# A change to a kernel

A Trainium2 kernel in raw Bass. Each change is traced through the code before it is run; then its result is given, and at the end why.

## The inputs

From the reference program:

~~~python
kernel_name = 'mk_cond_resid_d4_seqx_r4_0da226'
~~~

The reference program's inputs, by name, type and shape:

~~~text
x: float32 [2, 1024, 256]
cond_64: float32 [2, 64]
fside_16xSxS_0: float32 [16, 1024, 1024]
mask_BxS_bf1: bool [2, 1024]
mask_BxS_bk0: bool [2, 1024]
L0_cond_g_norm: float32 [256]
L0_cond_Wq: float32 [256, 1024]
L0_cond_Wkv: float32 [256, 128]
L0_cond_q_scale: float32 [64]
L0_cond_k_scale: float32 [64]
L0_cond_null_attn_bias: float32 [16]
L0_cond_w0: float32 [1, 256]
L0_cond_b0: float32 [256]
L0_cond_g0: float32 [256]
L0_cond_w1: float32 [256, 256]
L0_cond_b1: float32 [256]
L0_cond_g1: float32 [256]
L0_cond_w2: float32 [256, 16]
L0_cond_b2: float32 [16]
L0_cond_Wout: float32 [1024, 256]
L0_cond_g_out: float32 [256]
L1_cond_g_in: float32 [256]
L1_cond_null_attn_bias: float32 [16]
L1_cond_Wq: float32 [256, 1024]
L1_cond_Wkv: float32 [256, 128]
L1_cond_Wo: float32 [1024, 256]
L1_cond_g_out: float32 [256]
L2_cond_wt: float32 [8, 256]
L2_cond_wg: float32 [8, 64]
L2_cond_w_gate: float32 [8, 256, 128]
L2_cond_w_up: float32 [8, 256, 128]
L2_cond_w_down: float32 [8, 128, 256]
L2_cond_sw_gate: float32 [256, 256]
L2_cond_sw_up: float32 [256, 256]
L2_cond_sw_down: float32 [256, 256]
L3_cond_wt: float32 [8, 256]
L3_cond_wg: float32 [8, 64]
L3_cond_w_gate: float32 [8, 256, 128]
L3_cond_w_up: float32 [8, 256, 128]
L3_cond_w_down: float32 [8, 128, 256]
L3_cond_sw_gate: float32 [256, 256]
L3_cond_sw_up: float32 [256, 256]
L3_cond_sw_down: float32 [256, 256]
~~~

## The kernel

This version passes the check below. Parts that the changes do not touch are left out, as marked.

~~~python
import concourse.bass as bass
from concourse import mybir
from contextlib import ExitStack
F32 = mybir.dt.float32
F16 = mybir.dt.float16
I32 = mybir.dt.int32
U8 = mybir.dt.uint8
ALU = mybir.AluOpType
ACT = mybir.ActivationFunctionType
AX = mybir.AxisListType.X
P = 128
B, S, D = 2, 1024, 256
H, DH = 16, 64
INNER = H * DH
TILES = S // P
KC = D // P
HU = 4
HG = H // HU
UNITS = HG * B
STEPS = 2 * TILES
UW = HU * DH
E, M = 8, 128
SM = 256
G = 64
CHUNK = 4
CHUNKS = B * TILES // CHUNK
EB = E + SM // M
WS = 256.0
BIG = 60000.0
NEG = -1.0e30
EPS = 1e-5
TAB = S + P
class Plan:
    def __init__(self):
        self.steps = STEPS * UNITS * HU
        self.groups = []
        self.first_group = []
        for n in range(self.steps):
            self.first_group.append(len(self.groups))
            nk = self.tile(n) + 1
            for j in range(0, nk, 4):
                self.groups.append((n, j, min(4, nk - j)))
        self.first_group.append(len(self.groups))
    def tile(self, n):
        return (n // (UNITS * HU)) % TILES
    def layer(self, n):
        return n // (UNITS * HU * TILES)
    def unit(self, n):
        return n // HU
    def of(self, n):
        return range(self.first_group[n], self.first_group[n + 1])
    def at(self, n):
        return list(self.of(n)) if 0 <= n < self.steps else []
    def groups_done(self, n):
        return self.first_group[n + 1]
def model(nc, a, out):
    plan = Plan()
    N = plan.steps
    ctx = ExitStack()
    with ctx:
        def sb(name, shape, dt=F32):
            return ctx.enter_context(nc.sbuf_tensor(name, shape, dt))
        def pb(name, shape):
            return ctx.enter_context(nc.psum_tensor(name, shape, F32))
        def sem(name):
            return ctx.enter_context(nc.semaphore(name))
        table = nc.dram_tensor("rel_table", (H, P, TAB + P), F32).ap()
        x = sb("x", [P, B * TILES, D])
        bias = sb("bias", [P, 2, HU, S])
        moe_w = sb("moe_w", [P, 7680])
        wq = [sb(f"wq{i}", [P, 2, KC, INNER], F16) for i in range(2)]
        wkv = [sb(f"wkv{i}", [P, 2, KC, 2 * DH], F16) for i in range(2)]
        wo = [sb(f"wo{i}", [P, 2, INNER // P, D], F16) for i in range(2)]
        stage = sb("stage", [P, 2, 2048])
        k_a = [sb(f"k_a{i}", [P, B, S], F16) for i in range(2)]
        k_b = [sb(f"k_b{i}", [P, B, S], F16) for i in range(2)]
# ... lines 77 to 83 left out
        xt = sb("xt", [P, 2, 2, B, KC, P], F16)
        xn = sb("xn", [P, B, D])
# ... lines 86 to 106 left out
        ot_hi = sb("ot_hi", [P, UW], F16)
        ot_lo = sb("ot_lo", [P, UW], F16)
# ... lines 109 to 134 left out
        rel_f = sb("rel_f", [P, TILES])
        r_st = sb("r_st", [P, TILES, 6])
        r_mv = sb("r_mv", [P, TILES, 2])
        r_rs = sb("r_rs", [P, TILES])
        rh = moe_w[:, 0:2048].rearrange("p (k n) -> p k n", k=TILES)
        re = moe_w[:, 2048:4096].rearrange("p (k n) -> p k n", k=TILES)
        rht = moe_w[:, 4096:6144].rearrange("p (c k n) -> p c k n", c=KC, k=TILES)
        rvec = moe_w[:, 6144:7424].rearrange("p (v n) -> p v n", v=5)
        tab = moe_w[0:H, 0:TAB]
        wt_n = sb("wt_n", [E, 2, D])
        wg_n = sb("wg_n", [E, 2, G])
        cond_n = sb("cond_n", [B, G])
        wt_s = sb("wt_s", [P, 2, 2, KC, E], F16)
        wt_f = sb("wt_f", [P, 2, KC, E])
        wg_t = sb("wg_t", [G, 2, E])
        cond_t = sb("cond_t", [G, B])
        cond_b = p_lo[0:G, 0, :].bitcast(F32).rearrange("p (b n) -> p b n", b=B)
        lg_half = sb("lg_half", [P, 2, B, E])
        place = sb("place", [P, E])
# ... lines 154 to 163 left out
        def moe_view(layer, hl, off, n):
            base = 2 * off_base[off]
            size = off_size[off]
            return moe_h[layer][:, base + hl * size: base + hl * size + n]
# ... lines 168 to 175 left out
        aux = pb("aux", [P, 512])
        def heads(t, e):
            return t.rearrange("p (c e q) -> p e c q", e=2, q=P)[:, e]
        def free_banks(n):
            return 0 <= n < N - 4 and all(plan.tile(i) < TILES // 2 for i in range(n + 1, n + 4))
        def banks(n):
            if free_banks(n):
                return sc[1][:, 512:1024] if n % HU == 0 else aux, sc[n % 2][:, 512:1024]
            return aux, aux
        def sems(part, names):
            return {name: sem(part + "_" + name) for name in names.split()}
        setup = sems("setup", """mhalf ident rel kn0 place ones penalty big nss nrinv nkd nt nka nkb
                    mt cb lg lgh stats rstd z tanh h pt t mm tab""")
        s = sems("attn", """scores bias biased probs
                    pt p_hi p_lo pv
                    q_proj q_ss q_nd q_na q_t q_hi q_lo q_dup q_null null
                    x_st x_rs xn xt xt_hi xt_lo kv kv_act kv_r kv_d kv_v k_dup kt k_hi k_lo
                    d_null p_null denom r_den o_null o_raw o_n ot ot_hi ot_lo y y_s y_acc
                    y_st y_rs y_n x_new""")
        f = sems("moe", """xt xt_hi xt_lo logit shifted exp comb gu tenth leaky h h_hi h_lo down y out""")
        job_done = sem("job_done")
        dve_chain = sem("dve_chain")
        pool_chain = sem("pool_chain")
        table_in = [sem(f"table_in{i}") for i in range(HG)]
        table_rest = [sem(f"table_rest{i}") for i in range(HG)]
        s_bias = [sem(f"bias_in{i}") for i in range(2)]
        s_stage = [sem(f"stage_in{i}") for i in range(2)]
        s_in = {name: sem("in_" + name) for name in ("x", "rel", "w1", "w2", "head", "mask", "moe")}
        def bcast(ap, n):
            return bass.AP(ap.tensor, ap.offset, [[0, P], [1, n]])
        def flat(t):
            names_ = {3: "p a b -> p (a b)", 4: "p a b c -> p (a b c)"}
            return t.rearrange(names_[len(t.shape)]) if len(t.shape) > 2 else t
        jobs = []
        for i, pre in ((0, "L0_cond_"), (1, "L1_cond_")):
            w_o = a[pre + ("Wout" if i == 0 else "Wo")]
            jobs.append(([(a[pre + "Wkv"].rearrange("(k p) n -> p k n", p=P), 0, (KC, 2 * DH))],
                         [(flat(wkv[i][:, 0]), flat(wkv[i][:, 1]), 0, 256)], i, 2 * DH))
            jobs.append(([(a[pre + "Wq"].rearrange("(k p) n -> p k n", p=P), 0, (KC, INNER))],
                         [(flat(wq[i][:, 0]), flat(wq[i][:, 1]), 0, 2048)], i, INNER))
# ... lines 216 to 218 left out
            def ends(name):
                return moe_view(i, 0, name, sizes[name]), moe_view(i, 1, name, sizes[name])
# ... lines 221 to 231 left out
        PIECE = 256
        pieces = []
        job_end = []
# ... lines 235 to 247 left out
        def kv_acts(T):
            return 5 * min(T + 1, TILES) + 3 * max(0, T + 1 - TILES)
        def load_at(jn):
            return 4 * (jn - 3) + 1 + (TILES * HG // 2 if jn >= 6 else 0)
        def y_adds(u):
            T, at_ = divmod(u, UNITS)
            return T * (UNITS - B) + max(0, at_ - B + 1)
        def load_job(eng, jn):
            if jn >= 2:
                eng.wait_ge(job_done, job_end[jn - 2])
            for src, at_, (c, n_) in jobs[jn][0]:
                eng.dma_start(stage[:, jn % 2, at_:at_ + c * n_].rearrange("p (c n) -> p c n", c=c),
                              src).then_inc(s_stage[jn % 2], 16)
        def write_table(eng, hg, last):
            j0, j1 = (S - P, TAB) if last else (0, S - P)
            dst = bass.AP(table.tensor, hg * HU * P * (TAB + P) + j0,
                          [[P * (TAB + P), HU], [TAB + P + 1, P], [1, j1 - j0]])
            eng.dma_start(dst, tab[hg * HU:(hg + 1) * HU, j0:j1].unsqueeze(1).to_broadcast([HU, P, j1 - j0]))\
                .then_inc((table_in if last else table_rest)[hg], 16)
        def load_bias(eng, g):
            step, hg = g // HG, g % HG
            layer, t = step // TILES, step % TILES
            w = P * (t + 1)
            if g >= 2:
                eng.wait_ge(s["biased"], UNITS // HG * HU * (g - 1))
            if layer == 0:
                if step == 0:
                    eng.wait_ge(table_in[hg], 16)
                if step == 1:
                    eng.wait_ge(table_rest[hg], 16)
                src = table[hg * HU:(hg + 1) * HU, :, (TILES - 1 - t) * P + P - 1:TILES * P + P - 1]\
                    .rearrange("h p j -> p h j")
            else:
                src = a["fside_16xSxS_0"][hg * HU:(hg + 1) * HU, t * P:(t + 1) * P, 0:w]\
                    .rearrange("h p j -> p h j")
            eng.dma_start(bias[:, g % 2, :, 0:w], src).then_inc(s_bias[g % 2], 16)
        HEAD_LOADS = 13
        NU = N // HU
        U0 = NU // 2
        STEP_N = UNITS * HU
        FIRST, LAST = -20, N + 8
        TABLE_AT = {-17: 4, -15: 5, -14: 6, -10: 7, -8: 8}
        block = ctx.enter_context(nc.Block())
        @block.sync
        def _(sp):
            load_job(sp, 0)
            load_job(sp, 1)
            sp.dma_start(w1_sb[:, :, :], a["L0_cond_w1"].rearrange("(k p) n -> p k n", p=P)).then_inc(s_in["w1"], 16)
            sp.dma_start(w2_sb[:, :, :], a["L0_cond_w2"].rearrange("(k p) n -> p k n", p=P)).then_inc(s_in["w2"], 16)
            sp.dma_start(b2_sb[:, :], a["L0_cond_b2"].rearrange("(h a) -> h a", a=1)).then_inc(s_in["w2"], 16)
            load_job(sp, 2)
            sp.wait_ge(setup["tab"], 3)
            write_table(sp, 0, True)
            load_bias(sp, 0)
            for hg in range(1, HG):
                write_table(sp, hg, True)
            load_bias(sp, 1)
            write_table(sp, 0, False)
            n_jobs = 3
            for g in range(2, STEPS * HG):
                load_bias(sp, g)
                if g - 1 < HG:
                    write_table(sp, g - 1, False)
                if n_jobs < 10 and g == load_at(n_jobs) + 1:
                    load_job(sp, n_jobs)
                    n_jobs += 1
            for jn in range(n_jobs, len(jobs)):
                load_job(sp, jn)
            for ch in range(CHUNKS):
                sp.wait_ge(f["y"], CHUNK * EB * (CHUNKS + ch + 1))
                bt, t0 = divmod(ch * CHUNK, TILES)
                sp.dma_start(out[bt, t0 * P:(t0 + CHUNK) * P, :].rearrange("(t p) n -> p t n", p=P),
                             x[:, ch * CHUNK:(ch + 1) * CHUNK, :]).then_inc(f["out"], 16)
            sp.wait_ge(f["out"], 16 * CHUNKS)
        @block.gpsimd
        def _(pool):
            gp = nc.gpsimd
            chain = [0]
            def link(ins):
                chain[0] += 1
                ins.then_inc(pool_chain, 1)
                pool.wait_ge(pool_chain, chain[0])
# ... lines 330 to 339 left out
            def rel_rstd(r):
                pool.wait_ge(setup["stats"], r + 1)
                link(gp.tensor_scalar(r_rs[:, :], r_mv[:, :, 1], EPS, 0.0, ALU.add, ALU.add))
                gp.tensor_tensor(r_rs[:, :], r_rs[:, :], mhalf[:, 0:TILES], ALU.pow).then_inc(setup["rstd"], 1)
# ... lines 344 to 353 left out
            def piece(n):
                jn, hi, lo, at_, w, gain, gc = pieces[n]
                pool.wait_ge(s_stage[jn % 2], stage_value[jn])
                src = stage[:, jn % 2, at_:at_ + w]
                if gain is None:
                    link(gp.tensor_scalar(src, src, WS, 1.0, ALU.mult, ALU.mult))
                else:
                    link(gp.tensor_scalar(src, src, g_in[gain][:, gc:gc + 1], WS, ALU.mult, ALU.mult))
                link(gp.tensor_copy(hi, src))
                gp.tensor_tensor(lo, src, hi, ALU.subtract).then_inc(job_done, 1)
            split = [0]
            def split_to(n):
                while split[0] < n:
                    piece(split[0])
                    split[0] += 1
# ... lines 369 to 371 left out
            link(gp.tensor_tensor(null_r[:, :], null_r[:, :], mhalf[:, 0:1], ALU.pow))
            gp.tensor_scalar(null_r[:, :], null_r[:, :], 1e12, 1.0, ALU.min, ALU.mult).then_inc(setup["nrinv"], 1)
            for n in range(FIRST, LAST):
                m, k = divmod(n, HU)
# ... lines 376 to 418 left out
                for T in range(STEPS):
                    n0 = T * STEP_N
                    if n == n0 - 17:
                        pool.wait_ge(s["x_st"], T + 1)
                        link(gp.tensor_scalar(rstd[:, :], mv[:, :, 1], EPS, 0.0, ALU.add, ALU.add))
                        gp.tensor_tensor(rstd[:, :], rstd[:, :], mhalf[:, 0:B], ALU.pow).then_inc(s["x_rs"], 1)
                    if n == n0 - 11 and T < TILES:
                        pool.wait_ge(s["kv_act"], kv_acts(T))
                        link(gp.tensor_tensor(k_r[:, :], k_ss[:, :], mhalf[:, 0:B], ALU.pow))
                        gp.tensor_scalar(k_r[:, :], k_r[:, :], 1e12 / WS, 1.0, ALU.min, ALU.mult)\
                            .then_inc(s["kv_r"], 1)
                    if n == n0 - 9 and T < TILES:
                        pool.wait_ge(s["kv_d"], T + 1)
                        gp.tensor_copy(k_d[:, :, DH:2 * DH], k_d[:, :, 0:DH]).then_inc(s["k_dup"], 1)
                if k == 0 and 2 <= m <= NU + 1 and (m - 2) % UNITS >= B:
                    u = m - 2
# ... lines 435 to 447 left out
                        pool.wait_ge(s["y_n"], p_ + 1)
                        y_t = y_acc[:, bt, :]
                        link(gp.tensor_tensor(y_t, y_t, g_out[T // TILES][:, :], ALU.mult))
                        x_t = x[:, bt * TILES + T % TILES, :]
                        gp.tensor_tensor(x_t, x_t, y_t, ALU.add).then_inc(s["x_new"], 1)
                if n < 0 and split[0] < job_end[2]:
                    split_to(split[0] + 1)
                if k == 1 and job_end[2] <= split[0] < job_end[9] and n >= 2 * HU * load_at(pieces[split[0]][0]):
                    if split[0] == job_end[5]:
                        for hg in range(HG):
                            pool.wait_ge(table_rest[hg], 16)
                    split_to(split[0] + 1)
            split_to(job_end[9])
            pool.wait_ge(s["biased"], N)
            for en in range(2 * CHUNKS * EB):
                if split[0] < len(pieces):
                    split_to(split[0] + 1)
                pool.wait_ge(f["h_hi"], en + 1)
                gp.tensor_tensor(h_lo[:, en % 4, :], h_f[:, en % 2, :], h_hi[:, en % 4, :], ALU.subtract)\
                    .then_inc(f["h_lo"], 1)
        @block.scalar
        def _(act):
# ... lines 470 to 474 left out
            for i, pre in ((0, "L0_cond_"), (1, "L1_cond_")):
                act.dma_start(g_in[i][:, :], a[pre + ("g_norm" if i == 0 else "g_in")].rearrange("(k p) -> p k", p=P),
                              allow_slow_non_contiguous=True).then_inc(s_in["head"], 16)
                act.dma_start(g_out[i][:, :], bcast(a[pre + "g_out"], D)).then_inc(s_in["head"], 16)
                act.dma_start(null_b[i][:, :], bcast(a[pre + "null_attn_bias"], H)).then_inc(s_in["head"], 16)
# ... lines 480 to 490 left out
            def table_stage(p_):
                r, part = divmod(p_, 4)
                if part == 2:
                    act.wait_ge(setup["z"], r + 1)
                    ac.activation(re, rh, ACT.Tanh, scale=0.5).then_inc(setup["tanh"], 1)
                elif part == 3:
                    for kc in range(KC):
                        act.wait_ge(setup["pt"], KC * r + kc + 1)
                        ac.activation(rht[:, kc, :, :].rearrange("p k n -> p (k n)"), sc[kc][:, :], ACT.Copy)\
                            .then_inc(setup["t"], 1)
# ... lines 501 to 505 left out
            for n in range(FIRST, LAST):
# ... lines 507 to 511 left out
                if 0 <= i < N:
                    w = P * (plan.tile(i) + 1)
# ... lines 514 to 522 left out
                if k == 0 and 0 <= m - 2 < NU:
                    u = m - 2
                    act.wait_ge(s["y"], u + 1)
                    if u % UNITS < B:
                        if u >= UNITS:
                            act.wait_ge(s["x_new"], (u // UNITS - 1) * B + u % B + 1)
                        dst = y_acc[:, u % B, :]
                    else:
                        if y_adds(u) >= 2:
                            act.wait_ge(s["y_acc"], y_adds(u) - 1)
                        dst = y_s[:, :]
                    ac.activation(dst, first[:, 0:D], ACT.Copy, scale=1.0 / WS).then_inc(s["y_s"], 1)
                if k == 3 and 0 <= m + 2 < NU:
                    u = m + 2
# ... lines 537 to 543 left out
                    act.wait_ge(s["q_hi"], 2 * (u + 1))
                    ac.activation(q_a[0:DH, u % 2, :], q_b[0:DH, u % 2, :], ACT.Copy).then_inc(s["q_dup"], 1)
                if k == 1 and 0 <= m + 3 < NU:
                    u = m + 3
                    act.wait_ge(s["q_proj"], u + 1)
                    if u < U0:
                        if u >= 1:
# ... lines 551 to 556 left out
                def small():
                    for T in range(STEPS):
                        n0 = T * STEP_N
                        layer, t = divmod(T, TILES)
                        if n == n0 - 15:
                            act.wait_ge(s["xt"], T + 1)
                            if T >= 2:
                                act.wait_ge(s["q_proj"], UNITS * (T - 1))
                            ac.activation(xt[:, T % 2, 0, :, :, :].rearrange("p b c n -> p (b c n)"), second[:, :], ACT.Copy)\
                                .then_inc(s["xt_hi"], 1)
                        if n == n0 - 11:
                            act.wait_ge(s["kv"], T + 1)
                            if T >= 1:
                                act.wait_ge(s["kt"], T)
                            kv_ps = second[:, 0:B * 2 * DH].rearrange("p (b n) -> p b n", b=B)
                            if layer == 0:
                                for bt in range(B):
                                    ac.activation(k_sq[:, bt, :], kv_ps[:, bt, 0:DH], ACT.Square,
                                                  accum_out=k_ss[:, bt:bt + 1]).then_inc(s["kv_act"], 1)
                                    ac.activation(k_d[:, bt, 0:DH], kv_ps[:, bt, 0:DH], ACT.Copy).then_inc(s["kv_act"], 1)
                            else:
                                for i_ in range(2):
                                    ac.activation(k_d[:, :, i_ * DH:(i_ + 1) * DH], kv_ps[:, :, 0:DH], ACT.Copy,
                                                  scale=1.0 / WS).then_inc(s["kv_act"], 1)
                            ac.activation(v_s[layer][:, t::TILES, 0, :], kv_ps[:, :, DH:2 * DH], ACT.Copy, scale=1.0 / WS)\
                                .then_inc(s["kv_act"], 1)
                        if n == n0 - 7:
                            act.wait_ge(s["kt"], T + 1)
                            ac.activation(k_a[layer][:, :, t * P:(t + 1) * P],
                                          second[:, 0:B * P].rearrange("p (b n) -> p b n", b=B), ACT.Copy)\
                                .then_inc(s["k_hi"], 1)
                    if k == 2 and 0 <= m - 1 < NU:
                        u = m - 1
                        act.wait_ge(s["ot"], u + 1)
                        ac.activation(ot_hi[:, :], second[:, 0:UW], ACT.Copy).then_inc(s["ot_hi"], 1)
                now = plan.at(n)
                for j in range(max(1, len(now))):
                    if j < len(now):
                        gi = now[j]
                        nb = plan.groups[gi][2]
                        act.wait_ge(s["pt"], gi + 1)
                        if gi >= 4:
                            act.wait_ge(s["pv"], gi - 3)
                        ac.activation(p_hi[:, gi % 4, 0:nb * P], tp[gi % 2][:, 0:nb * P], ACT.Copy)\
# ... lines 601 to 603 left out
                if k == 3 and 0 <= m < NU:
                    u = m
                    act.wait_ge(s["d_null"], u + 1)
                    if u >= 1:
                        act.wait_ge(s["o_null"], u)
                    ac.activation(p_null[:, :], d_null[:, :], ACT.Exp).then_inc(s["p_null"], 1)
            def x_hi(cn):
                for kc, bank in enumerate((op, aux)):
                    act.wait_ge(f["xt"], KC * cn + kc + 1)
                    if cn >= 2 and kc == 0:
                        act.wait_ge(f["gu"], EB * (cn - 1))
                    ac.activation(mx_hi[:, cn % 2, kc, :], bank[:, :], ACT.Copy).then_inc(f["xt_hi"], 1)
            def gate_exp(cn):
                act.wait_ge(f["shifted"], cn + 1)
                ac.activation(gl[1][:, :, :], gl[0][:, :, :], ACT.Exp).then_inc(f["exp"], 1)
            x_hi(0)
            gate_exp(0)
            for en in range(2 * CHUNKS * EB):
                cn, e = divmod(en, EB)
                act.wait_ge(f["gu"], en + 1)
                if en >= 1:
                    act.wait_ge(f["leaky"], en)
                ac.activation(g_t, sc[en % 2][:, 0:512], ACT.Copy, scale=0.01 / WS).then_inc(f["tenth"], 1)
                act.wait_ge(f["h"], en + 1)
                if en >= 4:
                    act.wait_ge(f["down"], 2 * (en - 3))
                ac.activation(h_hi[:, en % 4, :], h_f[:, en % 2, :], ACT.Copy).then_inc(f["h_hi"], 1)
                if cn + 1 < 2 * CHUNKS and e == 4:
                    x_hi(cn + 1)
# ... lines 633 to 635 left out
        def _(dve):
            ve = nc.vector
            chain = [0]
            def link(ins):
                chain[0] += 1
                ins.then_inc(dve_chain, 1)
                dve.wait_ge(dve_chain, chain[0])
            def table_stage(p_):
                r, part = divmod(p_, 4)
                if r == 2:
                    for i in range(2):
                        dve.wait_ge(setup["mm"], 2 + i)
                        ve.tensor_scalar(tab[:, i * 512:(i + 1) * 512], tp[i][0:H, :], 0.5, b2_sb[:, 0:1],
                                         ALU.mult, ALU.add).then_inc(setup["tab"], 1)
                    ve.memset(tab[:, S:TAB], NEG).then_inc(setup["tab"], 1)
                elif part == 0:
                    if r == 0:
# ... lines 653 to 697 left out
            ve.tensor_tensor(kn_b[0:DH, :], aux[0:DH, 0:2 * P].rearrange("p (l n) -> p l n", l=2)[:, :, 0],
                             kn_a[0:DH, :], ALU.subtract).then_inc(setup["nkb"], 1)
            dve.wait_ge(setup["mt"], 1)
            link(ve.tensor_scalar(wt_f[:, :, :, :].rearrange("p l k e -> p (l k e)"), op[:, 0:32], WS, None, ALU.mult))
# ... lines 702 to 714 left out
            for n in range(FIRST, LAST):
# ... lines 716 to 728 left out
                if 0 <= i < N:
                    w = P * (plan.tile(i) + 1)
# ... lines 731 to 741 left out
                    else:
                        dve.wait_ge(s["bias"], g - TILES * HG + 1)
                    ve.tensor_tensor_reduce(out=biased[:, i % 2, 0:w], in0=sc[i % 2][:, 0:w],
                                            in1=bias[:, g % 2, i % HU, 0:w], scale=-1.0,
# ... lines 746 to 748 left out
                for T in range(STEPS):
# ... lines 750 to 752 left out
                    if n == n0 - 17:
# ... lines 754 to 758 left out
                        for bt in range(B):
                            last = ve.bn_aggr(mv[:, bt, :], st6[:, bt, :])
                        last.then_inc(s["x_st"], 1)
                    if n == n0 - 16:
                        dve.wait_ge(s["x_rs"], T + 1)
                        for bt in range(B):
                            last = ve.tensor_scalar(xn[:, bt, :], x[:, tiles[bt], :], mv[:, bt, 0:1],
                                                    rstd[:, bt:bt + 1], ALU.subtract, ALU.mult)
                        last.then_inc(s["xn"], 1)
                if k == 3 and 0 <= m + 2 < NU:
                    u = m + 2
                    dve.wait_ge(s["q_hi"], 2 * (u + 1))
                    for e in range(2):
                        ve.tensor_tensor(heads(q_a[DH:P, u % 2, :], e),
                                         first[e * DH:(e + 1) * DH, 0:UW].rearrange("p (c q) -> p c q", q=P),
                                         heads(q_b[0:DH, u % 2, :], e), ALU.subtract).then_inc(s["q_lo"], 1)
                def small():
                    for T in range(STEPS):
                        n0 = T * STEP_N
                        layer, t = divmod(T, TILES)
                        if n == n0 - 15:
                            dve.wait_ge(s["xt_hi"], T + 1)
                            ve.tensor_tensor(xt[:, T % 2, 1, :, :, :].rearrange("p b c n -> p (b c n)"), second[:, :],
                                             xt[:, T % 2, 0, :, :, :].rearrange("p b c n -> p (b c n)"), ALU.subtract)\
                                .then_inc(s["xt_lo"], 1)
                        if n == n0 - 11:
                            dve.wait_ge(s["kv_act"], kv_acts(T))
                            kv_ps = second[:, 0:B * 2 * DH].rearrange("p (b n) -> p b n", b=B)
                            ve.scalar_tensor_tensor(v_s[layer][:, t::TILES, 1, :], kv_ps[:, :, DH:2 * DH], 1.0 / WS,
                                                    v_s[layer][:, t::TILES, 0, :], ALU.mult, ALU.subtract)\
                                .then_inc(s["kv_v"], 1)
                        if n == n0 - 7:
                            dve.wait_ge(s["k_hi"], T + 1)
                            cols = slice(t * P, (t + 1) * P)
                            ve.tensor_tensor(k_b[layer][0:DH, :, cols],
                                             second[0:DH, 0:B * P].rearrange("p (b n) -> p b n", b=B),
                                             k_a[layer][0:DH, :, cols], ALU.subtract).then_inc(s["k_lo"], 1)
                    if k == 0 and 0 <= m + 1 < NU:
                        u = m + 1
                        hg = (u % UNITS) // B
                        dve.wait_ge(s["q_null"], u + 1)
                        if u >= 2:
                            dve.wait_ge(s["d_null"], u - 1)
                        ve.scalar_tensor_tensor(neg_null[:, u % 2, :], second[:, 0:HU], -1.0,
                                                null_b[u // U0][:, hg * HU:(hg + 1) * HU], ALU.mult, ALU.subtract)\
                            .then_inc(s["null"], 1)
                    if k == 2 and 0 <= m - 1 < NU:
                        u = m - 1
                        dve.wait_ge(s["ot_hi"], u + 1)
                        ve.tensor_tensor(ot_lo[:, :], second[:, 0:UW], ot_hi[:, :], ALU.subtract).then_inc(s["ot_lo"], 1)
                now = plan.at(n)
                for j in range(max(1, len(now))):
                    if j < len(now):
                        gi = now[j]
                        nb = plan.groups[gi][2]
                        dve.wait_ge(s["p_hi"], gi + 1)
                        ve.tensor_tensor(p_lo[:, gi % 4, 0:nb * P], tp[gi % 2][:, 0:nb * P],
                                         p_hi[:, gi % 4, 0:nb * P], ALU.subtract).then_inc(s["p_lo"], 1)
                    if j == 0:
                        small()
                for T in range(TILES):
                    if n == T * STEP_N - 10:
                        dve.wait_ge(s["kv_r"], T + 1)
                        for bt in range(B):
                            last = ve.scalar_tensor_tensor(k_d[:, bt, 0:DH], k_d[:, bt, 0:DH],
                                                           k_r[:, bt:bt + 1], k_scale[:, :], ALU.mult, ALU.mult)
                        last.then_inc(s["kv_d"], 1)
                for p_ in range(STEPS * B):
                    T, bt = divmod(p_, B)
# ... lines 828 to 832 left out
                    if n == HU * (mu + 2) + 2:
                        dve.wait_ge(s["y_rs"], p_ + 1)
                        ve.tensor_scalar(y_acc[:, bt, :], y_acc[:, bt, :], y_mv[:, 0:1], y_rs[:, 0:1],
                                         ALU.subtract, ALU.mult).then_inc(s["y_n"], 1)
            def x_lo(cn):
                for kc, bank in enumerate((op, aux)):
                    dve.wait_ge(f["xt_hi"], KC * cn + kc + 1)
                    ve.tensor_tensor(mx_lo[:, cn % 2, kc, :], bank[:, :], mx_hi[:, cn % 2, kc, :], ALU.subtract)\
                        .then_inc(f["xt_lo"], 1)
            def over_e(t_):
                return t_[:, :].unsqueeze(2).to_broadcast([P, CHUNK, E])
            def gate_shift(cn):
                layer, ch = divmod(cn, CHUNKS)
                bt = ch * CHUNK // TILES
                dve.wait_ge(f["logit"], cn + 1)
                link(ve.scalar_tensor_tensor(gl[2][:, :, :], aux[:, 0:CHUNK * E].rearrange("p (t e) -> p t e", t=CHUNK),
                                             0.5 / WS, lg_half[:, layer, bt, :].unsqueeze(1).to_broadcast([P, CHUNK, E]),
                                             ALU.mult, ALU.add))
                link(ve.reduce_max(gm[0][:, :], gl[2][:, :, :], AX))
                ve.tensor_tensor(gl[0][:, :, :], gl[2][:, :, :], over_e(gm[0]), ALU.subtract).then_inc(f["shifted"], 1)
            def gate_pick(cn):
                dve.wait_ge(f["exp"], cn + 1)
# ... lines 855 to 913 left out
        def _(pe):
            te = nc.tensor
            def three(out_, l_hi, l_lo, r_hi, r_lo, first, last):
                te.matmul(out_, l_hi, r_hi, start=first, stop=False)
                te.matmul(out_, l_hi, r_lo, start=False, stop=False)
                return te.matmul(out_, l_lo, r_hi, start=False, stop=last)
# ... lines 920 to 965 left out
            def release(b_):
                for sem_, value in free[b_]:
                    pe.wait_ge(sem_, value)
            def take(second_, *after):
                b_ = 2
                if free_banks(slot_n) and (second_ or slot_n % HU == 0):
                    b_ = slot_n % 2 if second_ else 1
                release(b_)
                free[b_] = after
            def pv(gi):
# ... lines 976 to 978 left out
                nk = plan.tile(n) + 1
# ... lines 980 to 982 left out
                if gi == plan.first_group[n] and plan.unit(n) % UNITS == 0 and h == 0:
                    pe.wait_ge(s["kv_v"], plan.unit(n) // UNITS + 1)
                pe.wait_ge(s["p_lo"], gi + 1)
                o_h = op[:, h * DH:(h + 1) * DH]
# ... lines 987 to 994 left out
            for n in range(FIRST, LAST):
# ... lines 996 to 1001 left out
                if 0 <= i < N:
                    layer, t, u = plan.layer(i), plan.tile(i), plan.unit(i)
# ... lines 1004 to 1007 left out
                    if h == 0:
                        pe.wait_ge(s["q_dup"], u + 1)
                        pe.wait_ge(s["q_lo"], 2 * (u + 1))
                        if u % UNITS == 0:
                            pe.wait_ge(s["k_lo"], u // UNITS + 1)
                    if i >= 2:
                        pe.wait_ge(s["biased"], i - 1)
# ... lines 1015 to 1026 left out
                if k == 0 and 0 <= m - 2 < NU:
                    u = m - 2
                    layer, hg = u // U0, (u % UNITS) // B
                    take(False, (s["y_s"], u + 1))
                    pe.wait_ge(s["ot_lo"], u + 1)
                    if u % U0 == 0:
                        pe.wait_ge(job_done, job_end[3 * layer + 2])
                    for cc in range(UW // P):
                        rows_ = hg * (UW // P) + cc
# ... lines 1036 to 1045 left out
                    for c in range(UW // P):
                        last = te.transpose(first[:, c * P:(c + 1) * P], q_n[:, u % 2, c * P:(c + 1) * P], ident[:, :])
                    last.then_inc(s["q_t"], 1)
                if k == 1 and 0 <= m + 3 < NU:
                    u = m + 3
                    layer = u // U0
                    T, hg, bt = u // UNITS, (u % UNITS) // B, u % B
                    take(False, (s["q_na"], u + 1), (s["q_ss"], HU * min(u + 1, U0)))
                    if hg == 0:
                        pe.wait_ge(s["xt_lo"], T + 1)
                        if T % TILES == 0:
                            pe.wait_ge(job_done, job_end[3 * layer + 1])
                    for kc in range(KC):
                        cols = slice(hg * UW, (hg + 1) * UW)
                        last = three(first[:, 0:UW], xt[:, T % 2, 0, bt, kc, :], xt[:, T % 2, 1, bt, kc, :],
                                     wq[layer][:, 0, kc, cols], wq[layer][:, 1, kc, cols],
                                     kc == 0, kc == KC - 1)
                    last.then_inc(s["q_proj"], 1)
                def small():
                    for T in range(STEPS):
                        n0 = T * STEP_N
                        layer, t = divmod(T, TILES)
                        if n == n0 - 15:
                            take(True, (s["xt_lo"], T + 1))
                            pe.wait_ge(s["xn"], T + 1)
                            for bt in range(B):
                                for kc in range(KC):
                                    at_ = (bt * KC + kc) * P
                                    last = te.transpose(second[:, at_:at_ + P], xn[:, bt, kc * P:(kc + 1) * P], ident[:, :])
                            last.then_inc(s["xt"], 1)
                        if n == n0 - 11:
                            take(True, (s["kv_v"], T + 1))
                            pe.wait_ge(s["xt_lo"], T + 1)
                            if t == 0:
                                pe.wait_ge(job_done, job_end[3 * layer])
                            for bt in range(B):
                                for kc in range(KC):
                                    last = three(second[:, bt * 2 * DH:(bt + 1) * 2 * DH],
                                                 xt[:, T % 2, 0, bt, kc, :], xt[:, T % 2, 1, bt, kc, :],
                                                 wkv[layer][:, 0, kc, :], wkv[layer][:, 1, kc, :],
                                                 kc == 0, kc == KC - 1)
                            last.then_inc(s["kv"], 1)
                        if n == n0 - 7:
                            take(True, (s["k_lo"], T + 1))
                            if layer == 0:
                                pe.wait_ge(s["k_dup"], T + 1)
                            for bt in range(B):
                                last = te.transpose(second[:, bt * P:(bt + 1) * P], k_d[:, bt, :], ident[:, :])
                            last.then_inc(s["kt"], 1)
                    if k == 0 and 0 <= m + 1 < NU:
                        u = m + 1
# ... lines 1097 to 1132 left out
            def x_t(cn):
                ch = cn % CHUNKS
                for kc, bank in enumerate((op, aux)):
# ... lines 1136 to 1138 left out
                    else:
                        pe.wait_ge(f["xt_lo"], KC * (cn - 1) + kc + 1)
                        if kc == 1:
                            pe.wait_ge(f["shifted"], cn)
                    if cn >= CHUNKS:
                        pe.wait_ge(f["y"], CHUNK * EB * (cn - CHUNKS + 1))
                    for i_ in range(CHUNK):
                        last = te.transpose(bank[:, i_ * P:(i_ + 1) * P], x[:, ch * CHUNK + i_, kc * P:(kc + 1) * P],
                                            ident[:, :])
                    last.then_inc(f["xt"], 1)
            def logits(cn):
                layer = cn // CHUNKS
                pe.wait_ge(f["xt_lo"], KC * (cn + 1))
                for i_ in range(CHUNK):
                    cols = slice(i_ * P, (i_ + 1) * P)
                    for kc in range(KC):
                        last = three(aux[:, i_ * E:(i_ + 1) * E], mx_hi[:, cn % 2, kc, cols], mx_lo[:, cn % 2, kc, cols],
                                     wt_s[:, layer, 0, kc, :], wt_s[:, layer, 1, kc, :], kc == 0, kc == KC - 1)
                last.then_inc(f["logit"], 1)
            def gate_up(en):
# ... lines 1159 to 1162 left out
                if cn % CHUNKS == 0:
                    pe.wait_ge(job_done, job_end[9 + 4 * layer] if e >= E else job_end[7 + 4 * layer])
                for name, at_ in (("gate", 0), ("up", 512)):
                    for kc in range(KC):
# ... lines 1167 to 1175 left out
            def down(en):
# ... lines 1177 to 1179 left out
                if cn % CHUNKS == 0:
                    pe.wait_ge(job_done, job_end[9 + 4 * layer] if e >= E else job_end[8 + 4 * layer])
                name, c0 = ("down", e * D) if e < E else ("sdown", (e - E) * D)
                size = 2048 if e < E else 512
# ... lines 1184 to 1205 left out
def kernel(**inputs):
# ... lines 1207 to 1211 left out
    for name, value in inputs.items():
# ... lines 1213 to 1216 left out
        aps[name] = nc.dram_tensor("in_" + name, v.shape, mybir.dt.from_np(v.dtype), kind="ExternalInput").ap()
    out = nc.dram_tensor("out", (B, S, D), F32, kind="ExternalOutput").ap()
# ... lines 1219 to 1221 left out
~~~

## The check

Each version is built for the chip and then run in the instruction-level simulator with its race detector on. The run must end, and the outputs must be finite and agree with the reference within bounds. A version can fail by a data race, a semaphore race, a deadlock, NaN or inf, wrong values, a read of memory that it has not written, or a refusal by the build. The simulator fills memory that was never written with NaN and refuses most reads of bytes that still belong to an earlier tile.

## Change 1, to the kernel above

~~~diff
--- before.py
+++ after.py
@@ -64,7 +64,7 @@
             return ctx.enter_context(nc.psum_tensor(name, shape, F32))
         def sem(name):
             return ctx.enter_context(nc.semaphore(name))
-        table = nc.dram_tensor("rel_table", (H, P, TAB + P), F32).ap()
+        table = nc.dram_tensor("rel_table", (H, TAB), F32).ap()
         x = sb("x", [P, B * TILES, D])
         bias = sb("bias", [P, 2, HU, S])
         moe_w = sb("moe_w", [P, 7680])
@@ -141,6 +141,7 @@
         rht = moe_w[:, 4096:6144].rearrange("p (c k n) -> p c k n", c=KC, k=TILES)
         rvec = moe_w[:, 6144:7424].rearrange("p (v n) -> p v n", v=5)
         tab = moe_w[0:H, 0:TAB]
+        xr = moe_w[:, 7168:7680].bitcast(F16).rearrange("p (a b c n) -> p a b c n", a=2, b=B, c=KC)
         wt_n = sb("wt_n", [E, 2, D])
         wg_n = sb("wg_n", [E, 2, G])
         cond_n = sb("cond_n", [B, G])
@@ -189,20 +190,24 @@
         s = sems("attn", """scores bias biased probs
                     pt p_hi p_lo pv
                     q_proj q_ss q_nd q_na q_t q_hi q_lo q_dup q_null null
-                    x_st x_rs xn xt xt_hi xt_lo kv kv_act kv_r kv_d kv_v k_dup kt k_hi k_lo
+                    x_st x_rs xn xt xt_hi xt_lo xr_hi xr_lo kv kv_act kv_r kv_d kv_v k_dup kt k_hi k_lo
                     d_null p_null denom r_den o_null o_raw o_n ot ot_hi ot_lo y y_s y_acc
                     y_st y_rs y_n x_new""")
         f = sems("moe", """xt xt_hi xt_lo logit shifted exp comb gu tenth leaky h h_hi h_lo down y out""")
         job_done = sem("job_done")
         dve_chain = sem("dve_chain")
         pool_chain = sem("pool_chain")
-        table_in = [sem(f"table_in{i}") for i in range(HG)]
-        table_rest = [sem(f"table_rest{i}") for i in range(HG)]
+        table_in = sem("table_in")
         s_bias = [sem(f"bias_in{i}") for i in range(2)]
         s_stage = [sem(f"stage_in{i}") for i in range(2)]
         s_in = {name: sem("in_" + name) for name in ("x", "rel", "w1", "w2", "head", "mask", "moe")}
         def bcast(ap, n):
             return bass.AP(ap.tensor, ap.offset, [[0, P], [1, n]])
+        def turned(t):
+            dims = [list(d) for d in t.ap]
+            step_, n_ = dims[-1]
+            dims[-1] = [-step_, n_]
+            return bass.AP(t.tensor, t.offset + (n_ - 1) * step_, dims)
         def flat(t):
             names_ = {3: "p a b -> p (a b)", 4: "p a b c -> p (a b c)"}
             return t.rearrange(names_[len(t.shape)]) if len(t.shape) > 2 else t
@@ -258,12 +263,9 @@
             for src, at_, (c, n_) in jobs[jn][0]:
                 eng.dma_start(stage[:, jn % 2, at_:at_ + c * n_].rearrange("p (c n) -> p c n", c=c),
                               src).then_inc(s_stage[jn % 2], 16)
-        def write_table(eng, hg, last):
-            j0, j1 = (S - P, TAB) if last else (0, S - P)
-            dst = bass.AP(table.tensor, hg * HU * P * (TAB + P) + j0,
-                          [[P * (TAB + P), HU], [TAB + P + 1, P], [1, j1 - j0]])
-            eng.dma_start(dst, tab[hg * HU:(hg + 1) * HU, j0:j1].unsqueeze(1).to_broadcast([HU, P, j1 - j0]))\
-                .then_inc((table_in if last else table_rest)[hg], 16)
+        def write_table(eng):
+            eng.wait_ge(setup["tab"], 3)
+            eng.dma_start(table[:, :], tab).then_inc(table_in, 16)
         def load_bias(eng, g):
             step, hg = g // HG, g % HG
             layer, t = step // TILES, step % TILES
@@ -271,12 +273,9 @@
             if g >= 2:
                 eng.wait_ge(s["biased"], UNITS // HG * HU * (g - 1))
             if layer == 0:
-                if step == 0:
-                    eng.wait_ge(table_in[hg], 16)
-                if step == 1:
-                    eng.wait_ge(table_rest[hg], 16)
-                src = table[hg * HU:(hg + 1) * HU, :, (TILES - 1 - t) * P + P - 1:TILES * P + P - 1]\
-                    .rearrange("h p j -> p h j")
+                if g == 0:
+                    eng.wait_ge(table_in, 16)
+                src = bass.AP(table.tensor, hg * HU * TAB + (TILES - 1 - t) * P, [[1, P], [TAB, HU], [1, w]])
             else:
                 src = a["fside_16xSxS_0"][hg * HU:(hg + 1) * HU, t * P:(t + 1) * P, 0:w]\
                     .rearrange("h p j -> p h j")
@@ -296,18 +295,12 @@
             sp.dma_start(w2_sb[:, :, :], a["L0_cond_w2"].rearrange("(k p) n -> p k n", p=P)).then_inc(s_in["w2"], 16)
             sp.dma_start(b2_sb[:, :], a["L0_cond_b2"].rearrange("(h a) -> h a", a=1)).then_inc(s_in["w2"], 16)
             load_job(sp, 2)
-            sp.wait_ge(setup["tab"], 3)
-            write_table(sp, 0, True)
+            write_table(sp)
             load_bias(sp, 0)
-            for hg in range(1, HG):
-                write_table(sp, hg, True)
             load_bias(sp, 1)
-            write_table(sp, 0, False)
             n_jobs = 3
             for g in range(2, STEPS * HG):
                 load_bias(sp, g)
-                if g - 1 < HG:
-                    write_table(sp, g - 1, False)
                 if n_jobs < 10 and g == load_at(n_jobs) + 1:
                     load_job(sp, n_jobs)
                     n_jobs += 1
@@ -454,8 +447,9 @@
                     split_to(split[0] + 1)
                 if k == 1 and job_end[2] <= split[0] < job_end[9] and n >= 2 * HU * load_at(pieces[split[0]][0]):
                     if split[0] == job_end[5]:
-                        for hg in range(HG):
-                            pool.wait_ge(table_rest[hg], 16)
+                        pool.wait_ge(table_in, 16)
+                    if split[0] == job_end[8]:
+                        pool.wait_ge(s["q_proj"], U0)
                     split_to(split[0] + 1)
             split_to(job_end[9])
             pool.wait_ge(s["biased"], N)
@@ -564,6 +558,14 @@
                                 act.wait_ge(s["q_proj"], UNITS * (T - 1))
                             ac.activation(xt[:, T % 2, 0, :, :, :].rearrange("p b c n -> p (b c n)"), second[:, :], ACT.Copy)\
                                 .then_inc(s["xt_hi"], 1)
+                            if layer == 0:
+                                if T >= 1:
+                                    act.wait_ge(s["q_proj"], UNITS * T)
+                                else:
+                                    act.wait_ge(setup["z"], 2)
+                                ac.activation(xr[:, 0, :, :, :].rearrange("p b c n -> p (b c) n"),
+                                              turned(second.rearrange("p (c n) -> p c n", n=P)), ACT.Copy)\
+                                    .then_inc(s["xr_hi"], 1)
                         if n == n0 - 11:
                             act.wait_ge(s["kv"], T + 1)
                             if T >= 1:
@@ -588,7 +590,9 @@
                     if k == 2 and 0 <= m - 1 < NU:
                         u = m - 1
                         act.wait_ge(s["ot"], u + 1)
-                        ac.activation(ot_hi[:, :], second[:, 0:UW], ACT.Copy).then_inc(s["ot_hi"], 1)
+                        o_t = second[:, 0:UW].rearrange("p (c q) -> p c q", q=P)
+                        ac.activation(ot_hi[:, :].rearrange("p (c q) -> p c q", q=P), turned(o_t) if u < U0 else o_t,
+                                      ACT.Copy).then_inc(s["ot_hi"], 1)
                 now = plan.at(n)
                 for j in range(max(1, len(now))):
                     if j < len(now):
@@ -781,6 +785,12 @@
                             ve.tensor_tensor(xt[:, T % 2, 1, :, :, :].rearrange("p b c n -> p (b c n)"), second[:, :],
                                              xt[:, T % 2, 0, :, :, :].rearrange("p b c n -> p (b c n)"), ALU.subtract)\
                                 .then_inc(s["xt_lo"], 1)
+                            if layer == 0:
+                                dve.wait_ge(s["xr_hi"], T + 1)
+                                ve.tensor_tensor(xr[:, 1, :, :, :].rearrange("p b c n -> p (b c) n"),
+                                                 turned(second.rearrange("p (c n) -> p c n", n=P)),
+                                                 xr[:, 0, :, :, :].rearrange("p b c n -> p (b c) n"), ALU.subtract)\
+                                    .then_inc(s["xr_lo"], 1)
                         if n == n0 - 11:
                             dve.wait_ge(s["kv_act"], kv_acts(T))
                             kv_ps = second[:, 0:B * 2 * DH].rearrange("p (b n) -> p b n", b=B)
@@ -805,7 +815,10 @@
                     if k == 2 and 0 <= m - 1 < NU:
                         u = m - 1
                         dve.wait_ge(s["ot_hi"], u + 1)
-                        ve.tensor_tensor(ot_lo[:, :], second[:, 0:UW], ot_hi[:, :], ALU.subtract).then_inc(s["ot_lo"], 1)
+                        o_t = second[:, 0:UW].rearrange("p (c q) -> p c q", q=P)
+                        ve.tensor_tensor(ot_lo[:, :].rearrange("p (c q) -> p c q", q=P), turned(o_t) if u < U0 else o_t,
+                                         ot_hi[:, :].rearrange("p (c q) -> p c q", q=P), ALU.subtract)\
+                            .then_inc(s["ot_lo"], 1)
                 now = plan.at(n)
                 for j in range(max(1, len(now))):
                     if j < len(now):
@@ -1052,12 +1065,15 @@
                     T, hg, bt = u // UNITS, (u % UNITS) // B, u % B
                     take(False, (s["q_na"], u + 1), (s["q_ss"], HU * min(u + 1, U0)))
                     if hg == 0:
+                        if layer == 0:
+                            pe.wait_ge(s["xr_lo"], T + 1)
                         pe.wait_ge(s["xt_lo"], T + 1)
                         if T % TILES == 0:
                             pe.wait_ge(job_done, job_end[3 * layer + 1])
                     for kc in range(KC):
                         cols = slice(hg * UW, (hg + 1) * UW)
-                        last = three(first[:, 0:UW], xt[:, T % 2, 0, bt, kc, :], xt[:, T % 2, 1, bt, kc, :],
+                        x_q = xr if layer == 0 else xt[:, T % 2]
+                        last = three(first[:, 0:UW], x_q[:, 0, bt, kc, :], x_q[:, 1, bt, kc, :],
                                      wq[layer][:, 0, kc, cols], wq[layer][:, 1, kc, cols],
                                      kc == 0, kc == KC - 1)
                     last.then_inc(s["q_proj"], 1)
@@ -1066,7 +1082,7 @@
                         n0 = T * STEP_N
                         layer, t = divmod(T, TILES)
                         if n == n0 - 15:
-                            take(True, (s["xt_lo"], T + 1))
+                            take(True, (s["xt_lo"], T + 1), (s["xr_lo"], min(T + 1, TILES)))
                             pe.wait_ge(s["xn"], T + 1)
                             for bt in range(B):
                                 for kc in range(KC):
~~~

### Trace

1. The hunks in order.
- `table` shrinks from (H, P, TAB+P) to (H, TAB) in DRAM.
- `xr` is a view of `moe_w[:, 7168:7680]` as F16.
- Semaphores `xr_hi` and `xr_lo` are new. `table_in` becomes a single semaphore and `table_rest` goes.
- `turned` reverses the last dim of an access pattern.
- `write_table` becomes one plain DMA, and `load_bias` for layer 0 reads with pattern `[[1, P], [TAB, HU], [1, w]]`.
- SP loses the interleaved table writes.
- Pool waits on `table_in` at `job_end[5]` and on `q_proj` >= U0 at `job_end[8]`.
- ScalarE adds the `xr` hi copy and turns `ot_hi`. VectorE adds the `xr` lo subtract and turns `ot_lo`.
- PE projects layer 0 from `xr`, waits on `xr_lo`, and adds `xr_lo` to the `take` at n0-15.

2. Is the new bias the old one in another order? The old write put tab[h, j] at row p, offset p+j, and the read began at (7-t)*128+127. So partition p got tab[h, (7-t)*128+127-p+j]. The new read gives tab[h, (7-t)*128+p+j], which is the old row 127-p. For t=0, p=127, j=127 the index is 896+127+127=1150, below TAB=1152. For t=7 it is 127+1023=1150. The last head at hg=3 stays inside 16*1152. All 1152 columns are written: two halves of 512 and `ve.memset(tab[:, S:TAB], NEG)`, three increments, and `eng.wait_ge(setup["tab"], 3)` covers them. Query rows are therefore reversed in layer 0, and causality lives in the NEG tail, so it reverses along.

3. Is the reversal applied and undone? `turned` makes the last dim step -1 from offset +127. `xr[:, 0]` viewed as (b c) n holds each 128-column group of the transpose backwards, so projected query p is token 127-p, matching the bias. Softmax, the null terms and the output are per query row. The transposed output is turned back per 128-column chunk while `u < U0`. Keys and values still use `xt`. Layer 1 uses `xt[:, T % 2]`. The arithmetic agrees.

4. Does removing the table waits leave a read early? SP waits on `table_in` at g=0 before the first load, and all later loads are issued after that wait on the same sequencer. Pool's `table_in` wait before job 6 protects `tab` from being overwritten. One DMA adds 16 to `table_in`, so no other increment can meet either wait.

5. Space of `xr`: 512 fp32 are 1024 F16 = 2*2*2*128, which fits. It overlaps `rvec`[4] (7168:7424). ScalarE waits `setup["z"]` >= 2 before the first write. Readers of `rvec` are in `table_stage`, partly left out. `TABLE_AT` puts stage 5 (r=1, part 1) at n=-15, the same n as the new wait. VectorE would block on `xr_hi` if that stage stood after its `small()`. Its printed loop tail has no table call and the loop head is left out, so a cycle is not shown.

6. Does `xr` clash with MoE weights? The layout of `moe_h` is left out. The guard stands at `split[0] == job_end[8]`, the start of job 9. load_at(9)=41, so job 9 starts at n >= 328, while q_proj for u=63 is issued at n=4*60+1=241. The wait on 64 can be met.

7. Is single-buffered `xr` overwritten early? For T=1, ScalarE waits q_proj >= 8. PE issues u=7 at n=4*4+1=17, which is n0-15 for n0=32, and that block stands before `small()`, whose transposes feed this copy. So the count is reached without a cycle. PE's u=8 is at n=21 and waits `xr_lo` >= 2. For T=7, q_proj >= 56 is met at n=209, likewise n0-15. VectorE's lo write follows `xr_hi`, hence the same projections. At T=8 the layer test stops the copies, and `take` asks for min(9, 8)=8, already reached.

8. Are the new operands legal? ScalarE and VectorE read fp32 PSUM and write F16 SBUF; VectorE has one PSUM input. `second.rearrange` is called on `aux` itself when `banks` returns `aux`; whether a handle takes it is the builder's affair and the printed lines do not decide it.

9. Neighbours of the added instructions: do the two engines now meet in one PSUM bank? ScalarE at n0-15 runs
`ac.activation(xt[:, T % 2, 0, ...], second[:, :], ACT.Copy).then_inc(s["xt_hi"], 1)`
and then the `xr` copy from `second`. Between them stands only the q_proj wait (z at T=0). By step 7 the q_proj wait is already met, since PE incremented it before `xt`. VectorE waits only `s["xt_hi"], T + 1` and then subtracts from `second` into `xt[:, T % 2, 1]`. Both engines are released by the same event. ScalarE's second read and VectorE's first read cover the same 512 columns and all four quadrants of one bank, and nothing orders them: `xr_hi` is awaited by VectorE only after its `xt_lo` instruction, and ScalarE never waits on `xt_lo` here.

10. Does that matter, both being reads? The Trainium skill's PSUM page says ScalarE read against VectorE read on one bank and quadrant raises `PSUM_COLLISION`, and that the colliding readers mostly get wrong data. Do the other pairs printed avoid this? `k_lo` waits `k_hi`, `ot_lo` waits `ot_hi`, `kv_v` waits all of `kv_acts(T)`, and `q_lo` waits both `q_hi` increments before its first read. Each VectorE read of a shared bank follows the last ScalarE read of it. In the new code `xr_lo` against `xr_hi` is ordered; only `xt_lo` against the `xr` copy is not. It recurs for T=0 to 7.

11. `take(True, (s["xt_lo"], T + 1), (s["xr_lo"], min(T + 1, TILES)))` holds the bank against PE until both lo subtracts end, so no write enters the conflict. The values read by a simulator that only looks for write hazards would still be right.

12. Weighing: the query reversal, the table, the buffer reuse and the counts hold on the printed lines. The one fault is the unordered pair of reads on one bank at n0-15, first met at n=-15. Whether the detector counts two reads as a bank conflict is the remaining doubt. The forecast is a PSUM bank conflict between ScalarE's `xr` copy and VectorE's `xt_lo`, by a modest margin over a pass.

Verdict before the run: it fails with a data race (chance of passing: 46 in 100).

### Result

The version failed with a data race.

~~~text
PsumBankConflict: PSUM bank conflict (core 0): Activation READ(aux) and the earlier DVE READ(aux) both use PSUM bank 7, partitions 0-31, and nothing orders them: the earlier instruction is DVE instruction #86 and engine Activation is only synchronized with DVE instructions through #85.
Prior Instruction I-10895 : DVE TensorTensor wait:S[attn_xt_hi]>=1 out=[dt.float16@xt_set+512:[[2048, 128], [1, 512]]] in=[dt.float32@aux_set:[[512, 128], [1, 512]], dt.float16@xt_set:[[2048, 128], [1, 512]]] op=AluOpType.subtract  update:S[attn_xt_lo]++1
Current Instruction I-3739 : ACT Activation wait:S[setup_z]>=2 out=[dt.float16@moe_w_set+14336:[[15360, 128], [1, 512]]] in=[dt.float32@aux_set+127:[[512, 128], [128, 4], [-1, 128]], 0, 1, 0] func=ActivationFunctionType.Copy  update:S[attn_xr_hi]++1
~~~

## Trying a fix

Step 9 found it. On `aux`, bank 7, the Activation `xr` copy, waiting on `setup_z` >= 2, is ordered only through DVE #85, while the `xt_lo` subtract is #86. VectorE must await `xr_hi` before #86, moving an existing wait.

~~~diff
--- before.py
+++ after.py
@@ -783,9 +783,10 @@
                         if n == n0 - 15:
                             dve.wait_ge(s["xt_hi"], T + 1)
+                            if layer == 0:
+                                dve.wait_ge(s["xr_hi"], T + 1)
                             ve.tensor_tensor(xt[:, T % 2, 1, :, :, :].rearrange("p b c n -> p (b c n)"), second[:, :],
                                              xt[:, T % 2, 0, :, :, :].rearrange("p b c n -> p (b c n)"), ALU.subtract)\
                                 .then_inc(s["xt_lo"], 1)
                             if layer == 0:
-                                dve.wait_ge(s["xr_hi"], T + 1)
                                 ve.tensor_tensor(xr[:, 1, :, :, :].rearrange("p b c n -> p (b c) n"),
                                                  turned(second.rearrange("p (c n) -> p c n", n=P)),
~~~

Both ScalarE reads of `second` now finish before either VectorE read for T = 0 to 7. The new risk is a cycle, but the `xr` copy needs only `z` >= 2 or earlier projections, none of which needs this `xt_lo`; the message shows `z` reached without #86. Counts and space are unchanged. A later fault in `moe_w` reuse or the reversed order could still have been hidden, so a pass is likely but not sure. Chance of passing: 85 in 100.

The patched version passed the check.

The pass confirms that the moved wait orders the reads of the bank and that no cycle arises; the patched version was not run on a chip. It is a cure that keeps the whole change. The only overlap it takes away, `xt_lo` with the `xr` copy, is the fault itself. The try said that VectorE "must await `xr_hi` before #86"; that is one of two orders, for the `xr` copy could instead wait on ScalarE for `s["xt_lo"]` >= T + 1, though that version was not run. The forecast's claim that `z` does not need this `xt_lo` rested on the message, as the lines that raise `z` are left out.

## Why change 1 failed

The deciding rule is on the Trainium skill's PSUM page: two engines must not access one bank and quadrant at once, reads against reads included. Before the change, `xt_hi` marked ScalarE's last read of `second` at this point, so VectorE's wait for it was enough. On trn2 overlapping reads raise `PSUM_COLLISION` and mostly return wrong data, so on a chip the run could end with that error and wrong values whenever the two overlap.

The trace in hindsight. The forecast was right, by the real cause. Step 9 decided it, and step 10 supplied the read-against-read rule. The result settles the doubt in step 12: the detector does count two reads as a bank conflict. The message already settles the doubt in step 8 over `second.rearrange` on `aux`, for it prints the turned view of `aux` as the operand of the `xr` copy. The patched version's pass settles step 5's open question, since a cycle there would have hung it; step 5 rested on left-out `table_stage` lines. Step 6 left the `moe_h` layout unseen; the pass showed no fault there.

To carry over. When a change adds a second read of a PSUM bank on one engine after the increment that releases another engine's read of it, check that the two reads are ordered, even though both only read: either the other engine waits for the added read, or the added read waits for the other engine's. Only reads in different quadrants of the bank need no such order.
